# A change to a kernel

A Trainium2 kernel in raw Bass. Each change is traced through the code before it is run; then its result is given, and at the end why.

## The inputs

The reference program's inputs, by name, type and shape:

~~~text
x: float32 [8, 256, 256]
condB_tauraws: float32 [8]
cond_256: float32 [8, 64]
condB_bn2: float32 [8]
cond_1024: float32 [8, 256]
itok_B_0_2: int32 [8]
itok_B_0_6: int32 [8]
itok_B_0_63: int32 [8]
L0_cond_tau_ctx: float32 []
L0_cond_Wg: float32 [256, 512]
L0_cond_bg: float32 [256]
L0_cond_Wn1: float32 [64, 256]
L0_cond_bn1: float32 [64]
L0_cond_Wsoma: float32 [256, 256]
L0_cond_bsoma: float32 [256]
L0_cond_Wtemp: float32 [256, 256]
L0_cond_btemp: float32 [256]
L0_cond_Wout: float32 [256, 256]
L0_cond_gamma: float32 [256]
L0_cond_beta: float32 [256]
L0_attn_in_proj_w: float32 [256, 1056]
L0_attn_conv_k: float32 [4, 1, 1056]
L0_attn_conv_b: float32 [1056]
L0_attn_theta: float32 [1, 1, 32, 16, 1]
L0_attn_decay_slopes: float32 [28]
L0_attn_anchor_slopes: float32 [4]
L0_attn_score_scale: float32 [32]
L0_attn_deriv_logits: float32 [3]
L0_attn_W_re: float32 [16, 16]
L0_attn_W_im: float32 [16, 16]
L0_attn_norm_scale: float32 [32]
L0_attn_out_proj_w: float32 [512, 256]
L0_cond2_W1: float32 [256, 64]
L0_cond2_b1: float32 [64]
L0_cond2_v: float32 [64]
L0_ffn_gate_w: float32 [256, 8]
L0_ffn_ew1: float32 [8, 256, 512]
L0_ffn_ew2: float32 [8, 256, 512]
L0_ffn_ew3: float32 [8, 512, 256]
L0_ffn_sw1: float32 [256, 512]
L0_ffn_sw2: float32 [256, 512]
L0_ffn_sw3: float32 [512, 256]
L1_cond_down_w: float32 [8, 256, 128]
L1_cond_down_b: float32 [8, 128]
L1_cond_up_w: float32 [8, 128, 256]
L1_cond_up_b: float32 [8, 256]
L1_cond_ln_g: float32 [8, 256]
L1_cond_ln_b: float32 [8, 256]
L1_attn_wq: float32 [256, 256]
L1_attn_wk: float32 [256, 256]
L1_attn_wv: float32 [256, 256]
L1_attn_wo: float32 [256, 256]
L1_attn_gq: float32 [256]
L1_attn_gk: float32 [256]
L1_attn_gv: float32 [256]
L1_attn_go: float32 [256]
L1_cond2_W: float32 [64, 256, 256]
L1_cond2_b: float32 [64, 256]
L1_ffn_weight: float32 [256, 256]
L1_ffn_bias: float32 [256]
~~~

## The kernel

This version passes the check below. Parts that the changes do not touch are left out, as marked.

~~~python
from contextlib import ExitStack
import concourse.bass as bass
import numpy as np
from concourse import mybir
F32 = mybir.dt.float32
BF16 = mybir.dt.bfloat16
F16 = mybir.dt.float16
I32 = mybir.dt.int32
ACT = mybir.ActivationFunctionType
ALU = mybir.AluOpType
AX = mybir.AxisListType
P = 128
B, S, D = 8, 256, 256
BT = 2
T = BT * S
TILES = B // BT
NS = T // P
DC = D // P
ND = 8
HID = 64
HEADS_B, HD_B = 32, 16
INNER = HEADS_B * HD_B
IC = INNER // P
C_IN = 2 * INNER + HEADS_B
TAPS = 4
NE, FF = 8, 512
EXPERTS = NE + 1
FC = FF // P
BLOCKS = TILES * NS
SLOTS = 2 * BLOCKS + NE
SLOT_PAIRS = SLOTS // 2
NH, HD = 16, 16
MAGIC = 12582912.0
TWO_PI = 6.283185307179586
TWO_PI_HI = 6.28125
TWO_PI_LO = TWO_PI - TWO_PI_HI
PI_SAFE = 3.1415925
NEG = -1e30
VEC_COLS = [("tau", 1 + ND), ("deriv", 3), ("bg", DC), ("btemp", DC), ("bsoma", DC), ("gamma", DC), ("beta", DC),
# ... lines 40 to 42 left out
VEC = {}
# ... lines 44 to 47 left out
NVEC = _at
WEIGHTS = {
# ... lines 50 to 53 left out
CONSTS = {
# ... lines 55 to 58 left out
EARLY = ["ident", "ones", "w_n1", "w_soma", "w_g", "w_n2", "dist", "w_temp", "w_out"]
MID = ["w_in", "head_sel", "head_sum", "w_re", "w_im", "w_proj", "w_1", "v_col", "pool_count", "w_route",
       "expert_no"]
N_EARLY, N_MID = len(EARLY) + 1, len(MID) + 1
DVE_MAXIMA, DVE_SLOPES, DVE_SUMS = 4, 23, 44
SLOT_STEPS, ORDER_STEPS = 20, 24
CHAIN = {"dve_1": 326, "act_1": 64, "dve_3": 212, "act_3": 98}
PAIRS = TILES // 2
class Signal:
    def __init__(self, sem, per_tile, before):
        self.sem, self.per_tile, self.before, self.given = sem, per_tile, before, 0
    def at(self, t, k, u=None):
        if u is None:
            return t * self.per_tile + (self.before + k)
        return t * (2 * self.per_tile) + (self.before + 2 * (k - 1) + u + 1)
def adaln_attention_ffn(nc, dram, out):
    with ExitStack() as ctx:
        def sb(name, shape, dt=F32):
            return ctx.enter_context(nc.sbuf_tensor(name, shape, dt))
        signals = []
        def signal(name, per_tile=1, before=0):
            signals.append((name, Signal(ctx.enter_context(nc.semaphore(name)), per_tile, before)))
            return signals[-1][1]
        def further(last, n, per_tile):
            signals.append((signals[0][0], Signal(last.sem, per_tile, last.before + n * last.per_tile)))
            return signals[-1][1]
        w = {n: sb(n, [p, *shape]) for n, (p, shape) in (WEIGHTS | CONSTS).items()}
        vecs = sb("vecs", [P, NVEC])
        def col(name, k=0, p=P):
            at = VEC[name][0] + k
            return vecs[0:p, at:at + 1]
        expert_w = sb("expert_w", [P, EXPERTS, 2 * DC * FF + FC * D])
        def up_weight(which, c, m):
            at = (which * DC + c) * FF + m * P
            return expert_w[:, 0, at:at + P]
        def down_weight(m, c):
            at = 2 * DC * FF + m * D + c * P
            return expert_w[:, 0, at:at + P]
        def routed_weight(e, at, n):
            return expert_w[:, bass.ds(e, 1), at:at + n].rearrange("p e n -> p (e n)")
# ... lines 99 to 121 left out
        UNITS = 22
        arena_a = sb("arena", [P, UNITS * T])
        spare = expert_w[:, :, :].rearrange("p e n -> p (e n)")
        EXPERT = 2 * DC * FF + FC * D
# ... lines 126 to 128 left out
                def unit(a, n=1, p=P):
                    return arena[0:p, a * T:(a + n) * T]
                def chunks(a, n, units=None):
                    return unit(a, units or n).rearrange("p (c n) -> p c n", c=n)
                def rows(a, n=2):
                    return unit(a, n).rearrange("p (s d) -> p s d", s=NS)
# ... lines 135 to 176 left out
                def part(at, n, pattern, **sizes):
                    return own[:, at:at + n].rearrange(pattern, **sizes)
# ... lines 179 to 185 left out
            def sm(self, at, n, p=P):
                return self.small[0:p, at:at + n]
            def bank(self, k, n=1, p=P):
                b = self.bank0 + k
                return psum[0:p, b, :] if n == 1 else psum[0:p, b:b + n, :]
            def bank_b(self, k, n):
                return psum_b[:, self.bank0 + k:self.bank0 + k + n, 0:T]
            def token_banks(self, k):
                return self.bank(k, 2).rearrange("p a (k d) -> p (a k) d", k=2)
        zpads = [sb("zpad_a", [P, 2, BT, TAPS - 1 + S]), sb("zpad_b", [P, 2, BT, TAPS - 1 + S])]
        psum = ctx.enter_context(nc.psum_tensor("psum", [P, 8, T], F32))
        psum_b = psum[:, :, :].rearrange("p a n -> p (a n)").bitcast(BF16).rearrange("p (a n) -> p a n", a=8)
        streams = [Stream(0, arena_a), Stream(1, arena_b)]
        A = streams[0]
# ... lines 200 to 215 left out
        x1_dram = nc.dram_tensor("x1_scratch", (TILES, P, DC, T), F32).ap()
        pooled_dram = nc.dram_tensor("pooled_scratch", (TILES, P, DC, T), F32).ap()
        rows_dram = nc.dram_tensor("rows_scratch", (TILES, P, NS, D), F32).ap()
        slot_in_dram = nc.dram_tensor("slot_in_scratch", (SLOTS, P, D), F32).ap()
        slot_out_dram = nc.dram_tensor("slot_out_scratch", (SLOTS, P, D), F32).ap()
        x2_dram = nc.dram_tensor("x2_scratch", (TILES, P, DC, T), F32).ap()
# ... lines 222 to 340 left out
        NG = 12 * BT
# ... lines 342 to 359 left out
        v_ready = signal("v_ready")
        pe_logits = signal("pe_logits", NG)
        row_max = signal("row_max", NG)
        probs_ready = signal("probs_ready", NG)
        pe_probs_t = signal("pe_probs_t", NG)
        probs_t = signal("probs_t", NG)
        pe_heads = signal("pe_heads", NG)
        heads_ready = signal("heads_ready", 2 * BT)
        pe_o = signal("pe_o")
# ... lines 369 to 375 left out
            def __init__(self, n):
                self.b, k = divmod(n, 12)
                self.s = 2 * self.b + (k >= 4)
                r = k % 4
                self.heads = [r, r + 4, r + 8, r + 12] if k < 4 else [r, r + 4] if k < 8 else [r + 8, r + 12]
                self.width = P if k < 4 else S
                self.first, self.last = k in (0, 4), k in (3, 11)
        def group(n):
            return Group(n)
        def period(sig):
            return sig.per_tile if sig in once else 2 * sig.per_tile
# ... lines 387 to 391 left out
            def load(name, dst, sig):
                sp.dma_start(dst, dram[name]).then_inc(sig.sem, 16)
            def fetch(dst, src, t, sig):
                sp.dma_start(dst, src[bass.ds(t, 1)].rearrange("a p c n -> (a p) c n")).then_inc(sig.sem, 16)
            def keep(dst, t, src, sig):
                sp.dma_start(dst[bass.ds(t, 1)].rearrange("a p c n -> (a p) c n"), src).then_inc(sig.sem, 16)
# ... lines 398 to 422 left out
            def shared_in(t):
                u = t % 2
                fetch(pooled_in[u], pooled_dram, t, ffn_in[u])
                fetch(x1_in[u], x1_dram, t, ffn_in[u])
                fetch(rows_in[u], rows_dram, t, rows_got[u])
# ... lines 428 to 467 left out
                        def own(dst, name, pattern, to=None):
                            src = dram[name][bass.ds(who, 1)].rearrange(pattern)
                            sp.dma_start(dst, src if to is None else src.broadcast_to(to)).then_inc(own_in[u].sem, 16)
# ... lines 471 to 517 left out
        def _(act):
            a = nc.scalar.activation
            def setup(ins):
                setup_act.given += 1
                ins.then_inc(setup_act.sem, 1)
                act.wait_ge(setup_act.sem, setup_act.given)
# ... lines 524 to 533 left out
            def step(t, ins, sig=None):
                sig = sig or chain
                sig.given += 1
                ins.then_inc(sig.sem, 1)
                act.wait_ge(sig.sem, t * period(sig) + (sig.before + sig.given))
# ... lines 539 to 566 left out
            def z_out(t, s, bank, which, chunk, copied, p=P):
                step(t, a(s.conv[which][0:p, :], s.bank(bank, p=p), ACT.Identity,
                          bias=col("conv_b", chunk, p), scale=col("conv_k", TAPS * chunk + TAPS - 1, p)))
                step(t, a(s.zpad[0:p, which, :, TAPS - 1:], s.bank(bank, p=p).rearrange("p (b n) -> p b n", b=BT),
                          ACT.Copy), copied)
# ... lines 572 to 637 left out
            def shared_expert(t):
                for n in range(2 * FC):
                    act.wait_ge(pe_up.sem, pe_up.at(t, n + 1))
                    step(t, a(act_h[n % 2], psum[:, 3 + n % 2, :], ACT.Tanh, scale=0.5), h_tanh)
            def slot_tanh_of(i, k):
                q = k % 2
                act.wait_ge(pe_slot_h.sem, pe_slot_h.at(i, k + 1))
                a(slot_h[q], psum[:, q, :], ACT.Tanh, scale=0.5).then_inc(slot_tanh.sem, 1)
            def slot_out_of(i, k):
                q = k % 2
                act.wait_ge(pe_slot_g_t.sem, pe_slot_g_t.at(i, k + 1))
                a(slot_g_t[q], psum[:, 4, :].rearrange("p (c n) -> p c n", c=FC), ACT.Copy).then_inc(slot_g_t_ready.sem, 1)
                act.wait_ge(pe_slot_out.sem, pe_slot_out.at(i, k + 1))
                act.wait_ge(slot_stored[q].sem, slot_stored[q].at(i, 0))
                a(slot_out[:, q, :], psum[:, 6, 0:D], ACT.Copy).then_inc(slot_out_ready.sem, 1)
                act.wait_ge(slot_out_ready.sem, slot_out_ready.at(i, k + 1))
                act.dma_start(slot_out_dram[bass.ds(i * 2 + k, 1)].rearrange("a p d -> (a p) d"), slot_out[:, q, :]) \
                    .then_inc(slot_stored[q].sem, 16)
            def adapter(t):
                for u, s in enumerate(streams):
                    act.wait_ge(pe_bottle.sem, pe_bottle.at(t, 1, u))
                    for b in range(BT):
                        step(t, a(s.bottle[:, b * S:(b + 1) * S], s.bank(0)[:, b * S:(b + 1) * S], ACT.Relu,
                                  bias=s.adapt_bd[:, b:b + 1]), bottle_ready if b else None)
                for u, s in enumerate(streams):
                    act.wait_ge(adapt_stats.sem, adapt_stats.at(t, 1, u))
                    step(t, a(s.sm(0, NS), s.stat_var, ACT.Sqrt, bias=col("eps5")), adapt_std)
            def mean_square(t, s, rows, scratch, done):
                for k in range(NS):
                    step(t, a(scratch[:, k, :], rows[:, k, :], ACT.Square, accum_out=s.sm(200 + k, 1)))
                step(t, a(s.sm(204, NS), s.sm(200, NS), ACT.Sqrt, bias=col("eps6"), scale=1.0 / D), done)
            def attention(t):
# ... lines 670 to 683 left out
                def probs_out(n, u, s):
                    g = group(n)
                    act.wait_ge(row_max.sem, row_max.at(t, n + 1, u))
                    if n >= 2:
                        act.wait_ge(pe_probs_t.sem, pe_probs_t.at(t, n - 1, u))
                    for j, head in enumerate(g.heads):
                        cols = slice(j * g.width, (j + 1) * g.width)
                        step(t, a(s.probs[n % 2][:, cols], s.bank(n % 2)[:, cols], ACT.Exp,
                                  bias=s.sm(320 + g.s * NH + head, 1), scale=s.sm(216 + g.s, 1),
                                  accum_out=s.sm(384 + g.s * NH + head, 1)), probs_ready if j == len(g.heads) - 1 else None)
                for n in range(NG):
                    for u, s in enumerate(streams):
                        probs_out(n, u, s)
# ... lines 697 to 704 left out
            def last_ffn(t):
                for u, s in enumerate(streams):
                    act.wait_ge(pe_f8.sem, pe_f8.at(t, 1, u))
                    step(t, a(s.half_t, s.bank(2, 2), ACT.Copy), half_ready)
# ... lines 709 to 728 left out
        def _(dve):
            v = nc.vector
            def setup(ins):
                setup_dve.given += 1
                ins.then_inc(setup_dve.sem, 1)
                dve.wait_ge(setup_dve.sem, setup_dve.given)
            def round_to_even(dst, src):
                return v.tensor_scalar(dst, src, MAGIC, MAGIC, ALU.add, ALU.subtract)
# ... lines 737 to 807 left out
            def float8_values(run, val, tmp, dst):
                run(v.tensor_scalar(val, val, 448.0, -448.0, ALU.min, ALU.max))
                run(v.tensor_scalar(tmp.bitcast(I32), val.bitcast(I32), 0x7F800000, None, ALU.bitwise_and))
                run(v.tensor_scalar(tmp, tmp, 2.0 ** -6, 1.5 * 2.0 ** 20, ALU.max, ALU.mult))
                run(v.tensor_tensor(val, val, tmp, ALU.add))
                run(v.tensor_tensor(dst, val, tmp, ALU.subtract))
            float8_values(setup, raw_f8, f8_tmp, f8_w[:, :, :].rearrange("p c d -> p (c d)"))
            chain = dve_chain_1
            def step(t, ins, sig=None, wait=True):
                sig = sig or chain
                sig.given += 1
                ins.then_inc(sig.sem, 1)
                at = (sig.sem, t * period(sig) + (sig.before + sig.given))
                if wait:
                    dve.wait_ge(*at)
                return at
            def averages(t, dst, src, decay_col, last):
                for c in range(DC):
                    for b in range(BT):
                        tokens = slice(b * S, (b + 1) * S)
                        end = (c, b) == (DC - 1, BT - 1)
                        step(t, v.tensor_tensor_scan(dst[:, c, tokens], decay_col.broadcast_to([P, S]), src[:, c, tokens],
                                                     0.0, ALU.mult, ALU.add), last if end else None, wait=end)
            def row_stats(t, s, rows, last):
                for k in range(NS):
                    step(t, v.bn_stats(s.sm(32 + 6 * k, 6), rows[:, k, :]), wait=k == NS - 1)
                step(t, v.memset(s.sm(620, 1), 0.0), wait=False)
                for k in range(NS):
                    end = k == NS - 1
                    step(t, v.bn_aggr(s.sm(24 + 2 * k, 2), s.sm(32 + 6 * k, 6)), last if end else None, wait=end)
# ... lines 838 to 870 left out
            def tap(t, s, which, chunk, p, j, last):
                acc = s.conv[which][0:p, :].rearrange("p (b n) -> p b n", b=BT)
                return step(t, v.scalar_tensor_tensor(acc, s.zpad[0:p, which, :, j:j + S],
                                                      col("conv_k", TAPS * chunk + j, p), acc, ALU.mult, ALU.add),
                            last if j == TAPS - 2 else None, wait=False)
# ... lines 876 to 904 left out
                def convolutions(c):
                    for u, s in enumerate(streams):
                        done = [None, None]
                        dve.wait_ge(val_copied.sem, val_copied.at(t, c + 1, u))
                        for j in range(TAPS - 1):
                            for which, chunk, last in ((0, c, val_ready), (1, IC + c, gconv_ready)):
                                if j:
                                    dve.wait_ge(*done[which])
                                elif which:
                                    dve.wait_ge(zg_copied.sem, zg_copied.at(t, c + 1, u))
                                done[which] = tap(t, s, which, chunk, P, j, last)
# ... lines 916 to 1002 left out
                    def cols(at):
                        return s.sm(at, NS * NE).rearrange("p (s e) -> p s e", s=NS)
                    def wide(at):
                        return s.sm(at, NS)[:, :, None].broadcast_to([P, NS, NE])
# ... lines 1007 to 1028 left out
            def order():
                def sort(ins):
                    sort_dve.given += 1
                    ins.then_inc(sort_dve.sem, 1)
                    dve.wait_ge(sort_dve.sem, sort_dve.given)
                N = NE * BLOCKS
                a, b = streams[0].sm, streams[1].sm
                def cols(t):
                    return t.rearrange("p (e k) -> p e k", e=NE)
                both, count, run, tmp = a(0, N), a(N, N), a(2 * N, N), a(3 * N, N)
                total, blocks, end, shift = (b(NE * k, NE) for k in range(4))
                sort(v.tensor_tensor(both.rearrange("p (e k) -> p k e", e=NE), picks[:, 0, :, :], picks[:, 1, :, :], ALU.add))
                dve.wait_ge(sort_pe.sem, 2)
                sort(v.tensor_copy(count, psum[:, 1, 0:N]))
                one = w["ones"][:, 0:1].broadcast_to([P, N])
                sort(v.tensor_tensor_scan(run, one, count, 0.0, ALU.mult, ALU.add))
                sort(v.tensor_reduce(out=total, in_=cols(count), axis=AX.X, op=ALU.add))
                sort(v.tensor_scalar(blocks, total, 1.0 / P, (P - 1) / P - 0.5 + 0.5 / P, ALU.mult, ALU.add))
                sort(round_to_even(blocks, blocks))
                sort(v.tensor_tensor_scan(end, one[:, 0:NE], blocks, 0.0, ALU.mult, ALU.add))
                sort(v.tensor_tensor(shift, end, blocks, ALU.subtract))
                sort(v.tensor_scalar(shift, shift, float(P), None, ALU.mult))
                sort(v.tensor_tensor(shift, shift, total, ALU.add))
                sort(v.tensor_tensor(shift, shift, cols(run)[:, :, BLOCKS - 1], ALU.subtract))
                sort(v.tensor_tensor(run, run, count, ALU.subtract))
                sort(v.tensor_tensor(run, run, psum[:, 0, 0:N], ALU.add))
                sort(v.tensor_tensor(cols(run), cols(run), shift[:, :, None].broadcast_to([P, NE, BLOCKS]), ALU.add))
                for c in range(2):
                    sort(v.tensor_tensor(cols(tmp), cols(run), picks[:, c, :, :].rearrange("p k e -> p e k"), ALU.mult))
                    sort(v.tensor_reduce(out=b(64, BLOCKS), in_=tmp.rearrange("p (e k) -> p k e", e=NE), axis=AX.X, op=ALU.add))
                    sort(v.tensor_copy(slots[:, c, :], b(64, BLOCKS)))
                assert sort_dve.given == SLOT_STEPS
                ended = b(128, SLOTS * (NE - 1), 1).rearrange("p (j e) -> p j e", j=SLOTS)
                dve.wait_ge(order_in.sem, 32)
                sort(v.tensor_tensor(ended, slot_block,
                                     end[0:1, None, 0:NE - 1].broadcast_to([1, SLOTS, NE - 1]), ALU.is_ge))
                sort(v.tensor_reduce(out=b(416, SLOTS, 1), in_=ended, axis=AX.X, op=ALU.add))
                sort(v.tensor_scalar(b(416, SLOTS, 1), b(416, SLOTS, 1), 1.0, None, ALU.add))
                sort(v.tensor_copy(slot_expert[:, :], b(416, SLOTS, 1)))
            def shared_expert(t):
                for u in (0, 1):
                    for m in range(FC):
                        n = u * FC + m
                        dve.wait_ge(h_tanh.sem, h_tanh.at(t, n + 1))
                        step(t, v.scalar_tensor_tensor(act_h[n % 2], act_h[n % 2], 1.0, psum[:, 3 + n % 2, :],
                                                       ALU.add, ALU.mult), h_read)
                        step(t, v.scalar_tensor_tensor(g_buf[:, m, :], act_h[n % 2], 0.5, psum[:, 5 + n % 2, :],
                                                       ALU.mult, ALU.mult), g_ready)
                    dve.wait_ge(pe_down.sem, pe_down.at(t, u + 1))
                    x1 = x1_in[u]
                    v.tensor_tensor(x1[:, 0, :], x1[:, 0, :], psum[:, 0, :], ALU.add)
                    step(t, v.tensor_tensor(x1[:, 1, :], x1[:, 1, :], psum[:, 7, :], ALU.add), x2_ready)
            def slot_gate(i, k):
                q = k % 2
                dve.wait_ge(slot_tanh.sem, slot_tanh.at(i, k + 1))
                v.scalar_tensor_tensor(slot_h[q], slot_h[q], 1.0, psum[:, q, :], ALU.add, ALU.mult) \
                    .then_inc(slot_h_ready.sem, 1)
                dve.wait_ge(slot_h_ready.sem, slot_h_ready.at(i, k + 1))
                dve.wait_ge(pe_slot_u.sem, pe_slot_u.at(i, k + 1))
                v.scalar_tensor_tensor(slot_g[q], slot_h[q], 0.5, psum[:, 2 + q, :], ALU.mult, ALU.mult) \
                    .then_inc(slot_g_ready.sem, 1)
            def slot_tokens(i, k):
                dve.wait_ge(pe_slot_t.sem, pe_slot_t.at(i, k + 1))
                v.tensor_copy(slot_t[:, k % 2, :, :], psum[:, 5, 0:D].rearrange("p (c n) -> p c n", c=DC)) \
                    .then_inc(slot_t_ready.sem, 1)
            def picked(t):
                for u, s in enumerate(streams):
                    at = bass.ds((t * 2 + u) * NS, NS)
                    step(t, v.tensor_copy(s.sm(608, 2 * NS).rearrange("p (c s) -> p c s", c=2), shares[:, :, at]))
                for u, s in enumerate(streams):
                    dve.wait_ge(gathered[u].sem, gathered[u].at(t, 2 * NS * 16))
                    for c in range(2):
                        for k in range(NS):
                            row, share, end = s.picked[0][:, k, :], s.sm(608 + NS * c + k, 1), k == NS - 1
                            if c == 0:
                                step(t, v.tensor_scalar(row, row, share, None, ALU.mult), wait=end)
                            else:
                                step(t, v.scalar_tensor_tensor(row, s.picked[1][:, k, :], share, row, ALU.mult, ALU.add),
                                     picked_sum if end else None, wait=end)
                for u, s in enumerate(streams):
                    dve.wait_ge(pe_picked_t.sem, pe_picked_t.at(t, 1, u))
                    dve.wait_ge(x2_in[u].sem, x2_in[u].at(t, 16))
                    step(t, v.tensor_tensor(s.x, s.x, s.bank(0, 2), ALU.add), x2_whole)
            def adapter(t):
                for u, s in enumerate(streams):
                    dve.wait_ge(pe_adapt.sem, pe_adapt.at(t, 1, u))
                    row_stats(t, s, s.token_banks(1), adapt_stats)
                for u, s in enumerate(streams):
                    dve.wait_ge(adapt_std.sem, adapt_std.at(t, 1, u))
                    step(t, v.reciprocal(s.sm(4, NS), s.sm(0, NS)))
                    for k in range(NS):
                        step(t, v.tensor_scalar(s.attn_in[:, k, :], s.token_banks(1)[:, k, :], s.stat[:, k, 0:1],
                                                s.sm(4 + k, 1), ALU.subtract, ALU.mult), wait=k == NS - 1)
                    dve.wait_ge(own_in[u].sem, own_in[u].at(t, 8 * BT * 16))
                    for k, op in ((0, ALU.mult), (1, ALU.add)):
                        for b in range(BT):
                            mine = s.attn_in[:, 2 * b:2 * b + 2, :]
                            row = s.adapt_rows[:, k, b, :][:, None, :].broadcast_to([P, 2, D])
                            step(t, v.tensor_tensor(mine, mine, row, op), adapt_ready if (b, k) == (1, 1) else None)
            def to_integers(t, s, rows, g, dst, scale_at, last):
                row = g_rows[:, g, :][:, None, :].broadcast_to([P, NS, D])
                step(t, v.tensor_tensor(s.scaled_in, rows, row, ALU.mult))
                top, scale, r = s.sm(212, NS), s.sm(scale_at, NS), s.sm(208, NS)
                step(t, v.tensor_reduce(out=top, in_=s.scaled_in, axis=AX.X, op=ALU.max, apply_absolute_value=True))
                step(t, v.tensor_tensor(top, top, r, ALU.mult))
                step(t, v.tensor_scalar(scale, top, 1e-5, 1.0 / 127, ALU.max, ALU.mult))
                step(t, v.reciprocal(top, scale))
                step(t, v.tensor_tensor(top, top, r, ALU.mult))
                step(t, v.tensor_tensor(s.scaled_in, s.scaled_in, top[:, :, None].broadcast_to([P, NS, D]), ALU.mult))
                step(t, round_to_even(dst, s.scaled_in), last)
            def diagonals(t, s, at, last):
                for k in range(NS):
                    end = k == NS - 1
                    step(t, v.tensor_scalar(s.row_diag[:, k, :], w["ident"][:, :], s.sm(at + k, 1), None, ALU.mult),
                         last if end else None, wait=end)
            def attention(t):
                dve.wait_ge(g_rows_in.sem, 16)
                for g in range(3):
                    for u, s in enumerate(streams):
                        if g == 0:
                            dve.wait_ge(rms_in.sem, rms_in.at(t, 1, u))
                            step(t, v.reciprocal(s.sm(208, NS), s.sm(204, NS)))
                        else:
                            dve.wait_ge(pe_int_t.sem, pe_int_t.at(t, g, u))
                        to_integers(t, s, s.attn_in, g, s.int_rows, 224 + 4 * g, int_ready)
                        if g == 0:
                            step(t, v.tensor_scalar(s.sm(216, NS), s.sm(224, NS), qk_scale[:, 0:1], None, ALU.mult))
                            step(t, v.tensor_scalar(s.sm(220, NS), s.sm(216, NS), -1.0, None, ALU.mult))
                        if g == 1:
                            diagonals(t, s, 228, diag_ready)
                        if g == 2:
                            step(t, v.tensor_scalar(s.sm(232, NS), s.sm(232, NS), w_scale[:, 2:3], None, ALU.mult))
                for u, s in enumerate(streams):
                    dve.wait_ge(pe_k.sem, pe_k.at(t, 1, u))
                    dve.wait_ge(scale_ready.sem, scale_ready.at(t, 1, u))
                    dve.wait_ge(out_stored[u].sem, out_stored[u].at(t, 0))
                    step(t, v.tensor_tensor(s.k_t, s.bank(0, 4), s.kscale_b[:, None, :].broadcast_to([P, 4, T]), ALU.mult),
                         k_ready)
                for u, s in enumerate(streams):
                    dve.wait_ge(pe_v.sem, pe_v.at(t, 1, u))
                    for k in range(NS):
                        end = k == NS - 1
                        step(t, v.tensor_scalar(s.v_rows[:, k, :], s.token_banks(2)[:, k, :], s.sm(232 + k, 1), None,
                                                ALU.mult), v_ready if end else None, wait=end)
                def maxima(n, u, s):
                    g = group(n)
                    dve.wait_ge(pe_logits.sem, pe_logits.at(t, n + 1, u))
                    at, per = g.s * NH, len(g.heads)
                    raw = s.sm(448 + at, NH)[:, g.heads[0]:g.heads[-1] + 1:4]
                    step(t, v.tensor_reduce(out=raw, in_=s.bank(n % 2).rearrange("p (j k) -> p j k", j=per),
                                            axis=AX.X, op=ALU.max))
                    step(t, v.tensor_scalar(s.sm(320 + at, NH)[:, g.heads[0]:g.heads[-1] + 1:4], raw,
                                            s.sm(220 + g.s, 1), None, ALU.mult), row_max)
                def probs_t_out(n, u, s):
                    g = group(n)
                    dve.wait_ge(pe_probs_t.sem, pe_probs_t.at(t, n + 1, u))
                    if n >= 2:
                        dve.wait_ge(pe_heads.sem, pe_heads.at(t, n - 1, u))
                    step(t, v.tensor_copy(s.probs_tt[n % 2], s.bank(2)), probs_t)
                def quotients(n, u, s):
                    g = group(n)
                    if g.last:
                        dve.wait_ge(pe_heads.sem, pe_heads.at(t, n + 1, u))
                        sums = s.sm(512 + g.s * NH, NH)
                        step(t, v.reciprocal(sums, s.sm(384 + g.s * NH, NH)))
                        step(t, v.tensor_tensor(s.head_out[:, g.s, :].rearrange("p (h d) -> p h d", h=NH),
                                                s.bank(3)[:, (g.s % 2) * D:(g.s % 2 + 1) * D].rearrange("p (h d) -> p h d", h=NH),
                                                sums[:, :, None].broadcast_to([P, NH, HD]), ALU.mult), heads_ready)
                for u, s in enumerate(streams):
                    maxima(0, u, s)
                for n in range(NG):
                    if n + 1 < NG:
                        for u, s in enumerate(streams):
                            maxima(n + 1, u, s)
                    for u, s in enumerate(streams):
                        probs_t_out(n, u, s)
                    if n >= 2:
                        for u, s in enumerate(streams):
                            quotients(n - 2, u, s)
                for n in (NG - 2, NG - 1):
                    for u, s in enumerate(streams):
                        quotients(n, u, s)
                for u, s in enumerate(streams):
                    dve.wait_ge(rms_in.sem, rms_in.at(t, 2, u))
                    step(t, v.reciprocal(s.sm(208, NS), s.sm(204, NS)))
                    to_integers(t, s, s.head_out, 3, s.y_rows, 236, int_ready)
                    step(t, v.tensor_scalar(s.sm(236, NS), s.sm(236, NS), w_scale[:, 3:4], None, ALU.mult))
                    diagonals(t, s, 236, diag_ready)
                for u, s in enumerate(streams):
                    dve.wait_ge(scale_ready.sem, scale_ready.at(t, 2, u))
                    dve.wait_ge(pe_o.sem, pe_o.at(t, 1, u))
                    step(t, v.tensor_tensor(s.f8_a[:, 0, :], s.bank(3), s.yscale_b, ALU.mult), wait=False)
                    step(t, v.tensor_tensor(s.f8_a[:, 1, :], s.bank(0), s.yscale_b, ALU.mult))
                    step(t, v.tensor_tensor(s.x, s.x, s.f8_a, ALU.add), x3_ready)
            def last_ffn(t):
                for u, s in enumerate(streams):
                    dve.wait_ge(pe_cat.sem, pe_cat.at(t, 1, u))
                    for c in range(DC):
                        for b in range(BT):
                            tokens = slice(b * S, (b + 1) * S)
                            step(t, v.tensor_scalar(s.f8_a[:, c, tokens], s.bank(1 + c)[:, tokens], s.cat_b[:, b, c:c + 1],
                                                    None, ALU.add), wait=(c, b) == (DC - 1, BT - 1))
                    given = []
                    def run(ins):
                        given.append(ins)
                        step(t, ins, f8_ready if len(given) == 5 else None)
                    float8_values(run, *(z.rearrange("p c n -> p (c n)") for z in (s.f8_a, s.f8_b, s.f8_q)))
                for u, s in enumerate(streams):
                    dve.wait_ge(half_ready.sem, half_ready.at(t, 1, u))
                    for c in range(DC):
                        end = c == DC - 1
                        step(t, v.scalar_tensor_tensor(s.out_t[:, c, :], s.half_t[:, c, :], col("fbias", c), s.x[:, c, :],
                                                       ALU.add, ALU.add), out_ready if end else None, wait=end)
            with dve.Fori(0, PAIRS) as t:
                condition(t)
                scan_attention(t)
                pool_prompt(t)
                route(t)
            order()
            with dve.Fori(0, PAIRS) as t:
                shared_expert(t)
            slot_tokens(0, 0)
            slot_gate(0, 0)
            slot_tokens(0, 1)
            with dve.Fori(0, SLOT_PAIRS - 1) as i:
                for k in (1, 2):
                    slot_gate(i, k)
                    slot_tokens(i, k + 1)
            slot_gate(SLOT_PAIRS - 1, 1)
            chain = dve_chain_3
            with dve.Fori(0, PAIRS) as t:
                picked(t)
                adapter(t)
                attention(t)
                last_ffn(t)
        @block.tensor
        def _(pe):
            mm = nc.tensor.matmul
            def add_up(dst, pairs):
                for k, (lhs, rhs) in enumerate(pairs):
                    ins = mm(dst, lhs, rhs, start=k == 0, stop=k == len(pairs) - 1)
                return ins
            dve_sums = setup_dve
            pe.wait_ge(dve_sums.sem, DVE_SUMS)
            pe.wait_ge(loads["early"].sem, 16 * N_EARLY)
            mm(psum[:, 0, 0:4], w["ones"][:, 0:1].broadcast_to([P, P]), sm(44, 4), start=True, stop=True).then_inc(setup_pe.sem, 1)
            pe.wait_ge(setup_dve.sem, DVE_SUMS + 1)
            def condition(t):
                for u, s in enumerate(streams):
                    pe.wait_ge(x_in[u].sem, x_in[u].at(t, 16))
                    pe.wait_ge(picks_ready.sem, picks_ready.at(t, 0, u))
                    add_up(s.bank(0, p=HID), [(w["w_n1"][:, c, :], s.x[:, c, :]) for c in range(DC)])
                    for e in range(DC):
                        ins = add_up(s.bank(1 + e), [(w["w_soma"][:, c, e * P:(e + 1) * P], s.x[:, c, :]) for c in range(DC)])
# ... lines 1283 to 1294 left out
                def mod_rows(s, d):
                    mm(s.bank(2 + d % 2), w["ident"][0:ND, d:d + 1].broadcast_to([ND, P]), s.mod,
                       start=True, stop=True).then_inc(pe_mod_rows.sem, 1)
# ... lines 1298 to 1331 left out
                def z_part(s, bank, at, width, done):
                    add_up(s.bank(bank, p=width), [(w["w_in"][:, c, at:at + width], s.cond[:, c, :]) for c in range(DC)]) \
                        .then_inc(done.sem, 1)
                def head_rows(s, bank, c, src):
                    return mm(s.bank(bank), w["head_sel"][:, c, :], src, start=True, stop=True)
# ... lines 1337 to 1420 left out
            def order():
                both = streams[0].sm(0, NE * BLOCKS)
                pe.wait_ge(order_in.sem, 32)
                pe.wait_ge(sort_dve.sem, 1)
                for bank, what in ((0, earlier), (1, w["ones"][:, 0:1].broadcast_to([P, P]))):
                    mm(psum[:, bank, 0:NE * BLOCKS], what, both, start=True, stop=True).then_inc(sort_pe.sem, 1)
# ... lines 1427 to 1444 left out
            def slot_turn(i, k):
                pe.wait_ge(slot_rows_in[k % 2].sem, slot_rows_in[k % 2].at(i, 16 * (k // 2 + 1)))
                for c in range(DC):
                    ins = nc.tensor.transpose(psum[:, 5, c * P:(c + 1) * P], slot_rows[:, k % 2, c * P:(c + 1) * P],
                                              w["ident"][:, :])
                ins.then_inc(pe_slot_t.sem, 1)
            def slot_up(i, k, which, done):
                expert = pe.value_load(slot_expert[0:1, bass.ds(i * 2 + k, 1)])
                if which == 0:
                    pe.wait_ge(slot_t_ready.sem, slot_t_ready.at(i, k + 1))
                add_up(psum[:, 2 * which + k % 2, :],
                       [(slot_t[:, k % 2, c, :], routed_weight(expert, (which * DC + c) * FF, FF)) for c in range(DC)]) \
                    .then_inc(done.sem, 1)
            def slot_turn_g(i, k):
                pe.wait_ge(slot_g_ready.sem, slot_g_ready.at(i, k + 1))
                for m in range(FC):
                    ins = nc.tensor.transpose(psum[:, 4, m * P:(m + 1) * P], slot_g[k % 2][:, m * P:(m + 1) * P],
                                              w["ident"][:, :])
                ins.then_inc(pe_slot_g_t.sem, 1)
            def slot_down(i, k):
                expert = pe.value_load(slot_expert[0:1, bass.ds(i * 2 + k, 1)])
                pe.wait_ge(slot_out_ready.sem, slot_out_ready.at(i, k))
                pe.wait_ge(slot_g_t_ready.sem, slot_g_t_ready.at(i, k + 1))
                add_up(psum[:, 6, 0:D],
                       [(slot_g_t[k % 2][:, m, :], routed_weight(expert, 2 * DC * FF + m * D, D)) for m in range(FC)]) \
                    .then_inc(pe_slot_out.sem, 1)
            def slot_step(i, k, last=False):
                slot_up(i, k, 0, pe_slot_h)
                slot_turn_g(i, k - 1)
                slot_up(i, k, 1, pe_slot_u)
                if not last:
                    slot_turn(i, k + 1)
                slot_down(i, k - 1)
            def picked(t):
                for u, s in enumerate(streams):
                    pe.wait_ge(out_ready.sem, out_ready.at(t, 0, u))
                    pe.wait_ge(picked_sum.sem, picked_sum.at(t, 1, u))
                    for c in range(DC):
                        for k in range(NS):
                            ins = nc.tensor.transpose(s.bank(c)[:, k * P:(k + 1) * P],
                                                      s.picked[0][:, k, c * P:(c + 1) * P], w["ident"][:, :])
                    ins.then_inc(pe_picked_t.sem, 1)
# ... lines 1487 to 1506 left out
                    ins.then_inc(pe_adapt.sem, 1)
            def integers_t(s, rows):
                for c in range(DC):
                    for k in range(NS):
                        ins = nc.tensor.transpose(s.bank_b(c, 1)[:, 0, k * P:(k + 1) * P], rows[:, k, c * P:(c + 1) * P],
                                                  ident_b[:, :])
                return ins
            def attention(t):
                for g in range(3):
                    for u, s in enumerate(streams):
                        pe.wait_ge(int_ready.sem, int_ready.at(t, g + 1, u))
                        if g == 1:
                            pe.wait_ge(q_ready.sem, q_ready.at(t, 1, u))
                        if g == 2:
                            pe.wait_ge(k_ready.sem, k_ready.at(t, 1, u))
                        integers_t(s, s.int_rows).then_inc(pe_int_t.sem, 1)
                        if g == 1:
                            pe.wait_ge(diag_ready.sem, diag_ready.at(t, 1, u))
                            mm(s.bank(2), w["ones"][:, 0:1].broadcast_to([P, P]), s.row_diag.rearrange("p s q -> p (s q)"),
                               start=True, stop=True).then_inc(pe_scale.sem, 1)
                    for u, s in enumerate(streams):
                        pe.wait_ge(int_t.sem, int_t.at(t, g + 1, u))
                        if g == 1:
                            pe.wait_ge(scale_ready.sem, scale_ready.at(t, 1, u))
                        if g < 2:
                            for k in range(4):
                                ins = add_up(s.bank(k), [(tern_qk[:, g, c, k * P:(k + 1) * P], s.int_tt[:, c, :])
                                                         for c in range(DC)])
                            ins.then_inc((pe_q, pe_k)[g].sem, 1)
                        else:
                            for k in range(NS):
                                ins = add_up(s.token_banks(2)[:, k, :],
                                             [(s.int_tt[:, c, k * P:(k + 1) * P], tern_vo[:, 0, c, :]) for c in range(DC)])
                            ins.then_inc(pe_v.sem, 1)
                def logits(n, u, s):
                    g = group(n)
                    if n == 0:
                        pe.wait_ge(v_ready.sem, v_ready.at(t, 1, u))
                    if n >= 2:
                        pe.wait_ge(probs_ready.sem, probs_ready.at(t, n - 1, u))
                    bank = s.bank(n % 2)
                    per = len(g.heads)
                    mm(bank.rearrange("p (j k) -> p j k", j=per)[:, :, g.width - P:], ident_b[:, :],
                       causal_a[:, 0:per * P].rearrange("p (j k) -> p j k", j=per), start=True, stop=False,
                       skip_group_check=True)
                    for j, head in enumerate(g.heads):
                        lanes = slice(32 * (head % 4), 32 * (head % 4) + 32)
                        ins = mm(bank[:, j * g.width:(j + 1) * g.width], s.q_t[lanes, head // 4, g.s * P:(g.s + 1) * P],
                                 s.k_t[lanes, head // 4, g.b * S:g.b * S + g.width], start=False, stop=j == per - 1,
                                 skip_group_check=True)
                    ins.then_inc(pe_logits.sem, 1)
                def transposed(n, u, s):
                    pe.wait_ge(probs_ready.sem, probs_ready.at(t, n + 1, u))
                    if n:
                        pe.wait_ge(probs_t.sem, probs_t.at(t, n, u))
                    for k in range(4):
                        ins = nc.tensor.transpose(s.bank(2)[:, k * P:(k + 1) * P], s.probs[n % 2][:, k * P:(k + 1) * P],
                                                  w["ident"][:, :])
                    ins.then_inc(pe_probs_t.sem, 1)
                def weighted(n, u, s):
                    g = group(n)
                    pe.wait_ge(probs_t.sem, probs_t.at(t, n + 1, u))
                    if g.first and g.s:
                        pe.wait_ge(heads_ready.sem, heads_ready.at(t, g.s, u))
                    for j, head in enumerate(g.heads):
                        for kc in range(g.width // P):
                            at = j * g.width + kc * P
                            col0 = (g.s % 2) * D + head * HD
                            ins = mm(s.bank(3)[:, col0:col0 + HD], s.probs_tt[n % 2][:, at:at + P],
                                     s.v_rows[:, 2 * g.b + kc, head * HD:(head + 1) * HD], start=kc == 0,
                                     stop=kc == g.width // P - 1)
                    ins.then_inc(pe_heads.sem, 1)
                for u, s in enumerate(streams):
                    logits(0, u, s)
                for n in range(NG):
                    if n + 1 < NG:
                        for u, s in enumerate(streams):
                            logits(n + 1, u, s)
                    for u, s in enumerate(streams):
                        transposed(n, u, s)
                    if n:
                        for u, s in enumerate(streams):
                            weighted(n - 1, u, s)
                for u, s in enumerate(streams):
                    weighted(NG - 1, u, s)
                for u, s in enumerate(streams):
                    pe.wait_ge(int_ready.sem, int_ready.at(t, 4, u))
                    integers_t(s, s.y_rows).then_inc(pe_int_t.sem, 1)
                    pe.wait_ge(diag_ready.sem, diag_ready.at(t, 2, u))
                    mm(s.bank(2), w["ones"][:, 0:1].broadcast_to([P, P]), s.row_diag.rearrange("p s q -> p (s q)"),
                       start=True, stop=True).then_inc(pe_scale.sem, 1)
                for u, s in enumerate(streams):
                    pe.wait_ge(int_t.sem, int_t.at(t, 4, u))
                    for e, bank in ((0, 3), (1, 0)):
                        ins = add_up(s.bank(bank), [(tern_vo[:, 1, c, e * P:(e + 1) * P], s.y_tt[:, c, :]) for c in range(DC)])
                    ins.then_inc(pe_o.sem, 1)
            def last_ffn(t):
                for u, s in enumerate(streams):
                    pe.wait_ge(x3_ready.sem, x3_ready.at(t, 1, u))
                    for e in range(DC):
                        for b in range(BT):
                            tokens = slice(b * S, (b + 1) * S)
                            ins = add_up(s.bank(1 + e)[:, tokens],
                                         [(s.cat_w[:, b, c, e * P:(e + 1) * P], s.x[:, c, tokens]) for c in range(DC)])
                    ins.then_inc(pe_cat.sem, 1)
                for u, s in enumerate(streams):
                    pe.wait_ge(f8_ready.sem, f8_ready.at(t, 1, u))
                    for e in range(DC):
                        ins = add_up(s.bank(2 + e), [(f8_w[:, c, e * P:(e + 1) * P], s.f8_q[:, c, :]) for c in range(DC)])
                    ins.then_inc(pe_f8.sem, 1)
            with pe.Fori(0, PAIRS) as t:
                condition(t)
                scan_attention(t)
                pool_prompt(t)
            order()
            pe.wait_ge(expert_in.sem, 5 * 16)
            with pe.Fori(0, PAIRS) as t:
                shared_expert(t)
            pe.wait_ge(late_expert_in.sem, (EXPERTS - 5) * 16)
            pe.wait_ge(sort_dve.sem, ORDER_STEPS)
            pe.wait_ge(x2_ready.sem, x2_ready.at(PAIRS, 0))
            slot_turn(0, 0)
            slot_up(0, 0, 0, pe_slot_h)
            slot_up(0, 0, 1, pe_slot_u)
            slot_turn(0, 1)
            with pe.Fori(0, SLOT_PAIRS - 1) as i:
                for k in (1, 2):
                    slot_step(i, k)
            slot_step(SLOT_PAIRS - 1, 1, last=True)
            slot_turn_g(SLOT_PAIRS - 1, 1)
            slot_down(SLOT_PAIRS - 1, 1)
            with pe.Fori(0, PAIRS) as t:
                picked(t)
                adapter(t)
                attention(t)
                last_ffn(t)
        for name, s in signals:
            per = period(s)
            if s.given and per and per != s.given: print("BAD", name, per, s.given)
def setup_arrays(inputs):
    f = {n: np.asarray(a) for n, a in inputs.items()}
    def rows(a, k):
        return a.reshape(k, P, -1).transpose(1, 0, 2)
    def lhs(a, k):
        return rows(a.T, k)
    vecs = np.zeros((P, NVEC), np.float32)
    def put(name, a):
        at, n = VEC[name]
        a = np.asarray(a)
        vecs[:a.shape[0], at:at + n] = a.reshape(a.shape[0], n)
    def chunk_cols(a, k):
        return a.reshape(k, P).T
    put("tau", np.broadcast_to(np.concatenate([f["L0_cond_tau_ctx"].reshape(1), f["condB_tauraws"]]), (P, 1 + ND)))
    put("deriv", np.broadcast_to(f["L0_attn_deriv_logits"], (P, 3)))
    for name, key in (("bg", "bg"), ("btemp", "btemp"), ("bsoma", "bsoma"), ("gamma", "gamma"), ("beta", "beta")):
        put(name, chunk_cols(f["L0_cond_" + key], DC))
    put("bn1", f["L0_cond_bn1"].reshape(HID, 1))
    put("bn2", f["condB_bn2"].reshape(ND, 1))
# ... lines 1665 to 1674 left out
    put("norm_re", np.tile(f["L0_attn_norm_scale"][:HD_B], P // HD_B).reshape(-1, 1))
    put("norm_im", np.tile(f["L0_attn_norm_scale"][HD_B:], P // HD_B).reshape(-1, 1))
# ... lines 1677 to 1680 left out
    def block_diagonal(a):
        out = np.zeros((P, P), np.float32)
        for k in range(P // HD_B):
            out[k * HD_B:(k + 1) * HD_B, k * HD_B:(k + 1) * HD_B] = a
        return out
# ... lines 1686 to 1732 left out
def kernel(**inputs):
    import concourse.bacc as bacc
    from concourse.bass_utils import run_bass_kernel_spmd
    nc = bacc.Bacc("TRN2", target_bir_lowering=False, num_devices=1)
    arrays = setup_arrays(inputs)
    dram = {n: nc.dram_tensor("in_" + n, a.shape, mybir.dt.from_np(a.dtype), kind="ExternalInput").ap()
            for n, a in arrays.items()}
    out = nc.dram_tensor("out_t", (TILES, P, DC, T), F32, kind="ExternalOutput").ap()
    adaln_attention_ffn(nc, dram, out)
    r = run_bass_kernel_spmd(nc, [{"in_" + n: a for n, a in arrays.items()}], core_ids=[0])
    y = np.asarray(r.results[0]["out_t"])
    return y.transpose(0, 3, 2, 1).reshape(B, S, D)
~~~

## The check

Each version is built for the chip and then run in the instruction-level simulator with its race detector on. The run must end, and the outputs must be finite and agree with the reference within bounds. A version can fail by a data race, a semaphore race, a deadlock, NaN or inf, wrong values, a read of memory that it has not written, or a refusal by the build. The simulator fills memory that was never written with NaN and refuses most reads of bytes that still belong to an earlier tile.

## Change 1, to the kernel above

~~~diff
--- before.py
+++ after.py
@@ -1105,7 +1105,6 @@
                             else:
                                 step(t, v.scalar_tensor_tensor(row, s.picked[1][:, k, :], share, row, ALU.mult, ALU.add),
                                      picked_sum if end else None, wait=end)
-                for u, s in enumerate(streams):
                     dve.wait_ge(pe_picked_t.sem, pe_picked_t.at(t, 1, u))
                     dve.wait_ge(x2_in[u].sem, x2_in[u].at(t, 16))
                     step(t, v.tensor_tensor(s.x, s.x, s.bank(0, 2), ALU.add), x2_whole)
@@ -1579,14 +1578,13 @@
                 for u, s in enumerate(streams):
                     logits(0, u, s)
                 for n in range(NG):
-                    if n + 1 < NG:
-                        for u, s in enumerate(streams):
+                    for u, s in enumerate(streams):
+                        if n + 1 < NG:
                             logits(n + 1, u, s)
+                        if n:
+                            weighted(n - 1, u, s)
                     for u, s in enumerate(streams):
                         transposed(n, u, s)
-                    if n:
-                        for u, s in enumerate(streams):
-                            weighted(n - 1, u, s)
                 for u, s in enumerate(streams):
                     weighted(NG - 1, u, s)
                 for u, s in enumerate(streams):
~~~

### Trace

1. The hunks, in order.
 - Hunk 1, vector `picked(t)`: the second `for u, s` header is removed. The waits on `pe_picked_t` and `x2_in[u]`, and the add of `s.bank(0, 2)` into `s.x` (signal `x2_whole`), now follow each stream's own sum.
 - Hunk 2, tensor `attention(t)`: the group loop becomes, per stream, `logits(n + 1)` then `weighted(n - 1)`, and afterwards `transposed(n)` for both streams. It touches banks 0 to 3 of each stream, `probs_tt`, `pe_logits`, `pe_heads`, `pe_probs_t`, `probs_t` and `heads_ready`.

2. Hunk 1, waits. Vector stream 0 raises `picked_sum` to 1, then waits `pe_picked_t.at(t, 1, 0)`, which is 1 in the first trip. The tensor side in stream 0 waits `out_ready.at(t, 0, 0)` and `picked_sum.at(t, 1, 0)` = 1, then transposes and increments. It does not need stream 1's sum. For stream 1 the values are 2 and 2, in the same order. No cycle appears on the printed lines. Who fills `x2_in` and `gathered` is in lines left out, so nothing is claimed of that side.

3. Hunk 1, data and counts. The add reads the stream's own two banks after their transposes have signalled. Each signal still receives the same number of steps, with stream 0 before stream 1. The unwaited row steps still end in a waited one (`end = k == NS - 1`). The per-tile totals are unchanged.

4. Hunk 2, buffers. Does moving `weighted(n - 1)` ahead of `transposed(n)` expose `probs_tt`? `weighted(n - 1)` reads slot `(n - 1) % 2` after `probs_t.at(t, n, u)`. The next writer of that slot is `probs_t_out(n + 1)`, which waits `pe_heads.at(t, n, u)`, the increment of `weighted(n - 1)`. That pair of waits protects the slot.

5. Hunk 2, first trips.
 - n = 0: logits(1,0), logits(1,1), transposed(0) for both.
 - n = 1: logits(2,0), weighted(0,0), logits(2,1), weighted(0,1), transposed(1) for both.
 - weighted(0,0) needs `probs_t` = 1 from `probs_t_out(0, 0)`, in vector trip 0. Before it the vector queue has maxima(1) for both streams, and logits(1) for both is already issued. This trip proceeds.

6. Can `weighted` stall on anything later in the vector queue? It also has `if g.first and g.s: pe.wait_ge(heads_ready.sem, heads_ready.at(t, g.s, u))`. `Group` gives `first` for k in (0, 4) and `s = 2 * b + (k >= 4)`. Groups 0 to 3 have s = 0, so weighted(0) to weighted(3) skip this wait. Group 4 has first true and s = 1, so weighted(4, 0) waits `heads_ready` for 0 * 8 + (0 + 0 + 0 + 1) = 1.

7. Who makes that first increment? Only `quotients` steps `heads_ready`, under `g.last`, with k in (3, 11). The first is quotients(3, 0). The vector loop calls `quotients(n - 2, u, s)`, so quotients(3, 0) is in trip n = 5, behind maxima(6,0), maxima(6,1), probs_t_out(5,0) and probs_t_out(5,1).

8. The tensor queue in its trip n = 5 is now: logits(6,0), weighted(4,0), logits(6,1), weighted(4,1), transposed(5,0), transposed(5,1). Its wait in weighted(4,0) for `heads_ready` >= 1 stands ahead of logits(6,1).
 On the vector queue, maxima(6,1) waits `pe_logits.at(t, 7, 1)` = 0 + (0 + 12 + 1 + 1) = 14. The increments of `pe_logits` are logits(0,0), (0,1), and so on to (6,0), which makes 13. The fourteenth is logits(6,1), behind the blocked wait.
 So the tensor engine waits for quotients(3,0), which is behind maxima(6,1), which waits for logits(6,1), which is behind the tensor engine's wait. The cycle closes.

9. Is there a second blocker? Yes: probs_t_out(5, u) waits `pe_probs_t` from transposed(5, u), which also now comes after weighted(4). In the order before the change, logits(6) and transposed(5) for both streams preceded weighted(4), so quotients(3) could be reached. Each engine has its own instruction stream and synchronizes only through semaphores, as the Trainium skill's architecture page states, so no other path supplies the count.

10. Does anything fail sooner? Trips 2 to 4 take only `probs_t` and `probs_ready` waits, whose producers were issued in earlier trips, and step 4 covers the moved reads. Hunk 1 shows no fault on the printed lines. The stall is fixed by program order in the first pair of tiles, on every schedule. The forecast is a deadlock in `attention`, at group 4 of stream 0.

Verdict before the run: it deadlocks (chance of passing: 2 in 100).

### Result

The version deadlocked.

~~~text
DeadlockException: Deadlock detected!
simulate(): machine quiescent with 32 timeline(s) still parked — deadlock:
  Core 0: DVE waits for PE, PE waits for DVE.
  The program has branches, so an instruction said to be still to come may never run.
  Core 0: DVE is stuck at I-4333 (TensorReduce, kernel.py:1177): pe_logits (Sem233) is 13 and must be >= 14. PE I-6288 (Matmult, kernel.py:1553) adds 1 on each pass of its loop, and PE is stuck in that loop at I-6471; 47 more instructions would add to it.
  Core 0: PE is stuck at I-6471 (M
~~~

## Trying a fix

Steps 7 and 8 found this: the vector engine's `pe_logits` 13 against 14 is `maxima(6, 1)`; PE's line is cut. `heads_ready` must be raised without logits or transposes queued behind `weighted`. Moving `quotients` one trip earlier supplies that for groups 4, 12 and 16 and keeps the tensor order.

~~~diff
--- before.py
+++ after.py
@@ -1202,10 +1202,9 @@
                     for u, s in enumerate(streams):
                         probs_t_out(n, u, s)
-                    if n >= 2:
+                    if n:
                         for u, s in enumerate(streams):
-                            quotients(n - 2, u, s)
-                for n in (NG - 2, NG - 1):
-                    for u, s in enumerate(streams):
-                        quotients(n, u, s)
+                            quotients(n - 1, u, s)
+                for u, s in enumerate(streams):
+                    quotients(NG - 1, u, s)
                 for u, s in enumerate(streams):
                     dve.wait_ge(rms_in.sem, rms_in.at(t, 2, u))
~~~

`quotients(3)` now ends vector trip 4 and needs only `weighted(3)`, issued ahead of `transposed(4)` in tensor trip 4, so `weighted(4)` can pass. Groups 12 and 16 follow the same way. Each group still gets one call per stream, so the counts of `heads_ready` and the chain stay. The remaining risks are the earlier write of `head_out`, whose placement is left out, and hunk 1 in later trips; both look small. Chance of passing: 91 in 100.

The patched version passed the check.

The run confirms that the group loop no longer stalls in the simulator; the patched version was not run on a chip. The patch cures the fault and keeps both hunks, though no run tested hunk 1 alone. In "needs only `weighted(3)`", only is false: quotients(3) also stands behind probs_t_out(4), which waits for transposed(4). It gives up the trip of slack before `quotients`. The doubt about `head_out` was a guess at left-out lines.

## Why change 1 failed

The rule comes from the code: a queue stops at its first unmet wait, so no producer of that wait may sit behind something that needs the stopped queue's later work. The tensor order before the change protected these lines.

A chip would hang too (not run): the waits are in the program, and the Trainium skill's page on debugging hangs lists an unsatisfiable set of semaphore waits as a cause.

The trace in hindsight. Steps 6 to 8 decided it, and their numbers recount. The result confirms the stall at maxima(6, 1).

Step 10 is false in "whose producers were issued in earlier trips": transposed(2) waits `probs_ready.at(t, 3, u)`, stepped by probs_out(2), which is in the scalar loop's own trip 2. The wait is still met, since probs_out(2) needs maxima(2) from vector trip 1.

Step 2's "which is 1 in the first trip" rested on declarations of `pe_picked_t` and `picked_sum` that are left out.

Step 9's second blocker, probs_t_out(5) behind transposed(5), no longer stands ahead of quotients(3) in the patched version. That version keeps hunk 1, so its pass eases the doubt about hunk 1 in the simulator.

To carry over. When work is moved earlier on one engine's queue, follow each wait it carries to the producer and list everything ahead of that producer on its own queue, and check whether any of it needs work that now stands behind the wait. Do so also for waits that only some trips take, such as `if g.first and g.s`.
